# A change to a kernel

A Trainium2 kernel in raw Bass. Each change is traced through the code before it is run; then its result is given, and at the end why.

## The inputs

From the reference program:

~~~python
kernel_name = 'mk_gnn_resnorm_d4_gnn_r8_47b7a5'
~~~

The reference program's inputs, by name, type and shape:

~~~text
x: float32 [12500, 64]
src: int32 [412500]
dst: int32 [412500]
edge_attr_32: float32 [412500, 32]
edge_type_64: int32 [412500]
edge_weight1: float32 [412500, 1]
L0_gnn_basis: float32 [64, 64, 64]
L0_gnn_comp: float32 [64, 64]
L0_gnn_bias: float32 [64]
L0_gnn_res_w: float32 [64, 64]
L0_gnn_res_b: float32 [64]
L0_gnn_gamma: float32 [64]
L0_gnn_beta: float32 [64]
L1_gnn_W1: float32 [64, 128]
L1_gnn_b1: float32 [128]
L1_gnn_W2: float32 [128, 64]
L1_gnn_b2: float32 [64]
L2_gnn_mW1: float32 [160, 128]
L2_gnn_mb1: float32 [128]
L2_gnn_mW2: float32 [128, 64]
L2_gnn_mb2: float32 [64]
L2_gnn_uW1: float32 [128, 128]
L2_gnn_ub1: float32 [128]
L2_gnn_uW2: float32 [128, 64]
L2_gnn_ub2: float32 [64]
~~~

## The kernel

This version passes the check below. Parts that the changes do not touch are left out, as marked.

~~~python
import numpy as np
import concourse.bass as bass
from concourse import mybir
from contextlib import ExitStack
F32 = mybir.dt.float32
I32 = mybir.dt.int32
ALU = mybir.AluOpType
ACT = mybir.ActivationFunctionType
AX = mybir.AxisListType
N = 12500
E = 412500
P = 128
NT = 98
NP = NT * P
LAST = N - (NT - 1) * P
K = 26
EB = K * P
NB = 124
NR = 64
NQ = 7
ACCW = NP + P
GRP = [(g * 4, min(4, NT - g * 4)) for g in range((NT + 3) // 4)]
EPS = 1e-5
def build(nc, x, xT, meta, wgt, efT, base, ident, iota, basis, compT, l0v, res_wT,
          W1, l1b1, W2, l1b2, mW1, mb1, mW2, mb2, uW1, ub1, uW2, ub2, out):
    ctx = ExitStack()
    with ctx:
        def sb(name, shape, dt=F32):
            return ctx.enter_context(nc.sbuf_tensor(name, shape, dt))
        def dram(name, shape, dt=F32):
            return nc.dram_tensor(name, shape, dt).ap()
        Wd = dram("Wd", (NR, 64 * 64))
        Yd = dram("Yd", (NP, NR * 64))
        Td = dram("Td", (NP, 64))
        Ud = dram("Ud", (NP, 64))
        Pd = dram("Pd", (NP, P))
        Qd = dram("Qd", (NP + P, P))
        idt = sb("idt", [P, P])
        io = sb("io", [P, P])
        ones = sb("ones", [P, P])
        basei = sb("basei", [P, NB + 1], I32)
        basef = sb("basef", [P, NB + 1])
        X = sb("X", [P, NT * 64])
        Z = sb("Z", [P, NT * 64])
        deg = sb("deg", [P, NT])
        dinv = sb("dinv", [P, NT])
        st1 = sb("st1", [P, NT])
        st2 = sb("st2", [P, NT])
        acc = sb("acc", [P, ACCW])
        vb = sb("vb", [P, 10 * 128])
        wA = sb("wA", [P, 256])
        wB = sb("wB", [P, 256])
        G = [sb(f"G{j}", [P, K * P]) for j in range(2)]
        OH = [sb(f"OH{j}", [P, K * P]) for j in range(2)]
        mt = [sb(f"mt{j}", [P, 3 * K], I32) for j in range(2)]
        wg = [sb(f"wg{j}", [P, K]) for j in range(2)]
        ix = [sb(f"ix{j}", [P, K], I32) for j in range(2)]
        rel = [sb(f"rel{j}", [P, K]) for j in range(2)]
        epsc = sb("epsc", [P, 1])
        PS = [ctx.enter_context(nc.psum_tensor(f"ps{i}", [P, 512], F32)) for i in range(8)]
# ... lines 61 to 66 left out
        def phase(names, body):
            with ExitStack() as s:
                sems = {n: s.enter_context(nc.semaphore(n)) for n in names}
                body(sems, s.enter_context(nc.Block()), s)
        def chain(eng, sem):
            n = [0]
            def link(ins):
                n[0] += 1
                ins.then_inc(sem, 1)
                eng.wait_ge(sem, n[0])
            return link
# ... lines 78 to 80 left out
        def setup(sm, block, s):
            bas = G[0][0:64, 0:2048], G[1][0:64, 0:2048]
            cT = OH[1][0:64, 0:64]
            ws = OH[0][0:64, 0:2048]
            @block.sync
            def _(e):
                loads = [(X[:, :], x), (idt[:, :], ident), (io[:, :], iota),
                         (basei[:, :], base.to_broadcast([P, NB + 1])),
                         (cT, compT), (bas[0], basis[:, 0:2048]), (bas[1], basis[:, 2048:4096])]
                loads += [(vec(i), l0v[i:i + 1, :].to_broadcast([P, 64])) for i in range(4)]
                loads += [(vec(V_B1, 128), l1b1.to_broadcast([P, 128])), (vec(V_B2), l1b2.to_broadcast([P, 64])),
                          (vec(V_MB1, 128), mb1.to_broadcast([P, 128])), (vec(V_MB2), mb2.to_broadcast([P, 64])),
                          (vec(V_UB2), ub2.to_broadcast([P, 64]))]
                for d, sr in loads:
                    e.dma_start(d, sr).then_inc(sm["l"], 16)
                e.wait_ge(sm["l"], 16 * len(loads))
                e.sem_inc(sm["go"], 1)
                for h in range(2):
                    e.wait_ge(sm["c"], 4 * h + 4)
                    e.dma_start(Wd[:, 2048 * h:2048 * h + 2048], ws).then_inc(sm["w"], 16)
                    e.wait_ge(sm["w"], 16 * (h + 1))
            @block.tensor
            def _(e):
                e.wait_ge(sm["go"], 1)
                for c in range(8):
                    nc.tensor.matmul(PS[c][0:64, :], cT, bas[c // 4][:, (c % 4) * 512:(c % 4) * 512 + 512],
                                     start=True, stop=True).then_inc(sm["m"], 1)
            @block.vector
            def _(e):
                nc.vector.memset(ones[:, :], 1.0)
                nc.vector.memset(epsc[:, :], EPS)
                nc.vector.memset(acc[:, :], 0.0)
                e.wait_ge(sm["go"], 1)
                nc.vector.tensor_copy(basef[:, :], basei[:, :])
                for c in range(8):
                    e.wait_ge(sm["m"], c + 1)
                    if c == 4:
                        e.wait_ge(sm["w"], 16)
                    nc.vector.tensor_copy(ws[:, (c % 4) * 512:(c % 4) * 512 + 512],
                                          PS[c][0:64, :]).then_inc(sm["c"], 1)
        phase(["l", "go", "m", "c", "w"], setup)
        def ytab(sm, block, s):
            xt = s.enter_context(nc.sbuf_tensor("xt", [64, 2, P], F32))
            st = [OH[0], G[0], OH[1], G[1]]
            Wr = Z[0:64, 0:4096]
            H = 2048
            def store(e, t):
                for h in range(2):
                    u = 2 * t + h
                    e.wait_ge(sm["cv"], 2 * (u + 1))
                    e.wait_ge(sm["ca"], 2 * (u + 1))
                    e.dma_start(Yd[t * P:(t + 1) * P, h * H:(h + 1) * H], st[u % 4][:, 0:H]).then_inc(sm[f"y{u % 4}"], 16)
            @block.sync
            def _(e):
                e.dma_start(Wr.rearrange("i (r o) -> i r o", o=64),
                            Wd.rearrange("r (i o) -> i r o", o=64)).then_inc(sm["w"], 16)
                for t in range(NT):
                    if t >= 2:
                        e.wait_ge(sm["m"], 8 * (t - 1))
                    e.dma_start(xt[:, t % 2, :], xT[:, t * P:(t + 1) * P]).then_inc(sm[f"x{t % 2}"], 16)
                    if t >= 1:
                        store(e, t - 1)
                store(e, NT - 1)
                for u in range(4):
                    e.wait_ge(sm[f"y{u}"], 16 * len(range(u, 2 * NT, 4)))
            @block.tensor
            def _(e):
                e.wait_ge(sm["w"], 16)
                for t in range(NT):
                    e.wait_ge(sm[f"x{t % 2}"], 16 * (t // 2 + 1))
                    for c in range(8):
                        if t:
                            e.wait_ge(sm["cv" if c % 2 == 0 else "ca"], 4 * (t - 1) + c // 2 + 1)
                        nc.tensor.matmul(PS[c][:, :], xt[:, t % 2, :], Wr[:, c * 512:(c + 1) * 512],
                                         start=True, stop=True).then_inc(sm["m"], 1)
            def evac(e, par, sem, copy):
                for t in range(NT):
                    for c in range(par, 8, 2):
                        u = 2 * t + c // 4
                        if u >= 4 and c % 4 == par:
                            e.wait_ge(sm[f"y{u % 4}"], 16 * (u // 4))
                        e.wait_ge(sm["m"], 8 * t + c + 1)
                        copy(st[u % 4][:, (c % 4) * 512:(c % 4) * 512 + 512], PS[c][:, :]).then_inc(sm[sem], 1)
            @block.vector
            def _(e):
                evac(e, 0, "cv", nc.vector.tensor_copy)
            @block.scalar
            def _(e):
                evac(e, 1, "ca", lambda d, sr: nc.scalar.activation(d, sr, ACT.Copy))
        phase(["w", "x0", "x1", "m", "cv", "ca", "y0", "y1", "y2", "y3"], ytab)
        def narrow(table, typed):
            F = 65 if typed else 64
            def body(sm, block, s):
                gv = [G[j][:, 0:K * F].rearrange("p (k f) -> p k f", f=F) for j in range(2)]
                oh = [OH[j][:, :].rearrange("p (k n) -> p k n", n=P) for j in range(2)]
                @block.sync
                def _(e):
                    def load(b, j):
                        e.dma_start(mt[j][:, :], meta[b]).then_inc(sm[f"m{j}"], 16)
                        if typed:
                            e.dma_start(wg[j][:, :], wgt[b]).then_inc(sm[f"m{j}"], 16)
                    load(0, 0)
                    with e.Fori(0, NB // 2, 1) as i:
                        for j in range(2):
                            e.wait_ge(sm["acc"], 2 * i + j + 2)
                            load(2 * i + j + 1, 1 - j)
                    for j in range(2):
                        e.wait_ge(sm[f"m{j}"], (32 if typed else 16) * (NB // 2 + 1 - j))
                @block.gpsimd
                def _(e):
                    with e.Fori(0, NB // 2, 1) as i:
                        for j in range(2):
                            e.wait_ge(sm["acc"], 2 * i + j + 1)
                            if typed:
                                e.wait_ge(sm["ix"], 2 * i + j + 1)
                            else:
                                e.wait_ge(sm[f"m{j}"], 16 * i + 16)
                            e.sem_inc(sm["pool"], 1)
                            idx = ix[j] if typed else mt[j]
                            for k in range(K):
                                e.indirect_dma_start(
                                    gv[j][:, k, 0:64], None, table,
                                    bass.IndirectOffsetOnAxis(ap=idx[:, k:k + 1], axis=0)).then_inc(sm[f"g{j}"], 16)
                @block.vector
                def _(e):
                    e.sem_inc(sm["acc"], 2)
                    def prep(b, j, n):
                        e.wait_ge(sm[f"m{j}"], (32 if typed else 16) * n)
                        if typed:
                            nc.vector.scalar_tensor_tensor(out=ix[j][:, :], in0=mt[j][:, 0:K], scalar=float(NR),
                                                           in1=mt[j][:, 2 * K:3 * K], op0=ALU.mult,
                                                           op1=ALU.add).then_inc(sm["ix"], 1)
                        nc.vector.tensor_scalar(rel[j][:, :], mt[j][:, K:2 * K], basef[:, bass.ds(b, 1)], None,
                                                ALU.subtract).then_inc(sm["rel"], 1)
                        e.wait_ge(sm["rel"], b + 1)
                        nc.vector.tensor_tensor(oh[j], bc_t(io[:, :], K, P), bc_f(rel[j][:, :], K, P),
                                                ALU.is_equal).then_inc(sm["oh"], 1)
# ... lines 218 to 221 left out
                    with e.Fori(0, NB // 2, 1) as i:
                        for j in range(2):
# ... lines 224 to 231 left out
                            e.wait_ge(sm["acc"], b + 2)
                            dst = acc[0:F, bass.ds(at, P)]
                            nc.vector.tensor_tensor(dst, dst, PS[j][0:F, 0:P], ALU.add).then_inc(sm["acc"], 1)
                @block.tensor
                def _(e):
                    with e.Fori(0, NB // 2, 1) as i:
                        for j in range(2):
                            e.wait_ge(sm["oh"], 2 * i + j + 1)
                            if typed:
                                e.wait_ge(sm["mul"], 2 * i + j + 1)
                            else:
                                e.wait_ge(sm[f"g{j}"], 16 * K * i + 16 * K)
                            e.wait_ge(sm["acc"], 2 * i + j + 1)
                            for k in range(K):
                                last = nc.tensor.matmul(PS[j][0:F, 0:P], gv[j][:, k, :], oh[j][:, k, :],
                                                        start=(k == 0), stop=(k == K - 1))
                            last.then_inc(sm["pe"], 1)
            phase(["m0", "m1", "g0", "g1", "acc", "ix", "pool", "rel", "oh", "mul", "pe"], body)
        def layer_norm(e, link, src, dst, tmp, sm):
            link(nc.vector.tensor_reduce(st1[:, :], src, AX.X, ALU.add))
            link(nc.vector.tensor_scalar(st1[:, :], st1[:, :], 1.0 / 64, None, ALU.mult))
# ... lines 253 to 269 left out
            def _(e):
                e.dma_start(wA[0:64, 0:64], res_wT).then_inc(sm["w"], 16)
                for g, (t0, n) in enumerate(GRP):
                    if g >= 2:
                        e.wait_ge(sm["pe"], g - 1)
                    e.dma_start(xt[:, g % 2, 0:n * P], xT[:, t0 * P:(t0 + n) * P]).then_inc(sm[f"x{g % 2}"], 16)
# ... lines 276 to 335 left out
            def _(e):
                roots(e, sm, 1, bn[1])
                roots(e, sm, 2, st2[:, :])
                roots(e, sm, 3, dinv[:, :])
# ... lines 340 to 342 left out
                def _(e):
                    e.dma_start(table.rearrange("(t p) f -> p t f", p=P), z3).then_inc(sm["o"], 16)
                    e.wait_ge(sm["o"], 16)
# ... lines 346 to 348 left out
                def _(e):
                    for g, (t0, n) in enumerate(GRP):
                        if g >= 4:
                            e.wait_ge(sm["c"], g - 3)
                        for t in range(n):
                            last = nc.tensor.transpose(PS[g % 4][0:64, t * P:(t + 1) * P], z3[:, t0 + t, :], idt[:, :])
                        last.then_inc(sm["t"], 1)
                @block.vector
                def _(e):
                    nc.vector.memset(acc[0:64, NP:ACCW], 0.0)
                    for g, (t0, n) in enumerate(GRP):
                        e.wait_ge(sm["t"], g + 1)
                        nc.vector.tensor_copy(acc[0:64, t0 * P:(t0 + n) * P], PS[g % 4][0:64, 0:n * P]).then_inc(sm["c"], 1)
# ... lines 362 to 366 left out
            def _(e):
                e.dma_start(wA[0:64, 0:128], W1).then_inc(sm["w"], 16)
                e.dma_start(wB[:, 0:64], W2).then_inc(sm["w"], 16)
# ... lines 370 to 419 left out
            def _(e):
                def relu(g):
                    n = GRP[g][1]
                    e.wait_ge(sm["a"], 2 * g + 2)
                    nc.scalar.activation(hb[g % 2][:, 0:n * P], hb[g % 2][:, 0:n * P], ACT.Relu).then_inc(sm["h"], 1)
                for g, (t0, n) in enumerate(GRP):
                    relu(g)
                    e.wait_ge(sm["t"], g + 1)
                    if g >= 2:
                        e.wait_ge(sm["q"], g - 1)
                    nc.scalar.activation(hT[g % 2][:, 0:n * P], PS[2 + g % 2][:, 0:n * P], ACT.Copy).then_inc(sm["c"], 1)
# ... lines 431 to 434 left out
            def _(e):
                e.dma_start(wA[0:64, 0:128], mW1[0:64, :]).then_inc(sm["w"], 16)
                e.dma_start(wA[0:64, 128:256], mW1[64:128, :]).then_inc(sm["w"], 16)
                for g, (t0, n) in enumerate(GRP):
                    e.wait_ge(sm["ep"], g + 1)
                    e.wait_ge(sm["eq"], g + 1)
                    e.dma_start(Pd[t0 * P:(t0 + n) * P, :].rearrange("(t p) f -> p t f", p=P),
                                pq[g % 2][:, 0:n, 0:128]).then_inc(sm[f"o{g % 2}"], 16)
                    e.dma_start(Qd[t0 * P:(t0 + n) * P, :].rearrange("(t p) f -> p t f", p=P),
                                pq[g % 2][:, 0:n, 128:256]).then_inc(sm[f"o{g % 2}"], 16)
                e.wait_ge(sm["zq"], 1)
                e.dma_start(Qd[NP:NP + P, :], G[0][:, 0:P]).then_inc(sm["oz"], 16)
                e.wait_ge(sm["oz"], 16)
                e.wait_ge(sm["o0"], 32 * 13)
                e.wait_ge(sm["o1"], 32 * 12)
# ... lines 450 to 499 left out
            def _(e):
                roots(e, sm, 1, st2[:, :])
                def xcopy(g):
                    n = GRP[g][1]
                    e.wait_ge(sm["xt"], g + 1)
                    nc.scalar.activation(xT2[g % 2][:, 0:n * P], PS[g % 2][0:64, 0:n * P], ACT.Copy).then_inc(sm["xc"], 1)
                for g, (t0, n) in enumerate(GRP):
                    xcopy(g)
                    e.wait_ge(sm["pp"], 2 * g + 1)
                    if g >= 2:
                        e.wait_ge(sm[f"o{g % 2}"], 32 * (g // 2))
                    b = PS[2 + g % 2][:, 0:n * P].rearrange("p (t f) -> p t f", f=P)
                    nc.scalar.activation(pq[g % 2][:, 0:n, 0:128], b, ACT.Copy).then_inc(sm["ep"], 1)
        def wide(sm, block, s):
            oh = [OH[j][:, :].rearrange("p (k n) -> p k n", n=P) for j in range(2)]
            gv = [G[j][:, :].rearrange("p (k n) -> p k n", n=P) for j in range(2)]
            ef = [s.enter_context(nc.sbuf_tensor(f"ef{j}", [P, 8 * P], F32)) for j in range(2)]
            qw = [s.enter_context(nc.sbuf_tensor(f"qw{j}", [P, P], F32)) for j in range(2)]
            hid = Z[:, 0:1536].rearrange("p (a n) -> p a n", a=3)
            oT = Z[:, 1536:2560].rearrange("p (a n) -> p a n", a=2)
            CH = [list(range(4 * q, min(4 * q + 4, K))) for q in range(NQ)]
            @block.sync
            def _(e):
                for r in range(4):
                    e.dma_start(wA[32 * r:32 * r + 32, 0:128], mW1[128:160, :]).then_inc(sm["w"], 16)
                def load(b, j):
                    e.dma_start(mt[j][:, :], meta[b]).then_inc(sm[f"m{j}"], 16)
                    e.dma_start(ef[j][:, :], efT[b]).then_inc(sm[f"f{j}"], 16)
                    at = e.value_load(basei[0:1, bass.ds(b, 1)], min_val=0, max_val=N - 1)
                    e.dma_start(qw[j][:, :], Qd[bass.ds(at, P), :]).then_inc(sm[f"f{j}"], 16)
                load(0, 0)
                with e.Fori(0, NB // 2, 1) as i:
                    for j in range(2):
                        e.wait_ge(sm["acc"], 2 * i + j + 2)
                        load(2 * i + j + 1, 1 - j)
                for j in range(2):
                    e.wait_ge(sm[f"m{j}"], 16 * (NB // 2 + 1 - j))
                    e.wait_ge(sm[f"f{j}"], 32 * (NB // 2 + 1 - j))
            @block.gpsimd
            def _(e):
                with e.Fori(0, NB // 2, 1) as i:
                    for j in range(2):
                        e.wait_ge(sm["acc"], 2 * i + j + 1)
                        e.wait_ge(sm[f"m{j}"], 16 * i + 16)
                        e.sem_inc(sm["pool"], 1)
                        for k in range(K):
                            e.indirect_dma_start(gv[j][:, k, :], None, Pd,
                                                 bass.IndirectOffsetOnAxis(ap=mt[j][:, k:k + 1], axis=0)
                                                 ).then_inc(sm[f"g{j}"], 16)
            @block.vector
            def _(e):
                e.sem_inc(sm["acc"], 2)
                def prep(b, j, n):
                    e.wait_ge(sm[f"m{j}"], 16 * n)
                    nc.vector.tensor_scalar(rel[j][:, :], mt[j][:, K:2 * K], basef[:, bass.ds(b, 1)], None,
                                            ALU.subtract).then_inc(sm["rel"], 1)
                    e.wait_ge(sm["rel"], b + 1)
                    nc.vector.tensor_tensor(oh[j], bc_t(io[:, :], K, P), bc_f(rel[j][:, :], K, P),
                                            ALU.is_equal).then_inc(sm["oh"], 1)
                prep(0, 0, 1)
                with e.Fori(0, NB // 2, 1) as i:
                    for j in range(2):
# ... lines 562 to 573 left out
                        e.wait_ge(sm["acc"], b + 2)
                        dst = acc[:, bass.ds(at, P)]
                        nc.vector.tensor_tensor(dst, dst, PS[4 + j][:, 0:P], ALU.add).then_inc(sm["acc"], 1)
            @block.scalar
            def _(e):
                with e.Fori(0, NB // 2, 1) as i:
                    for j in range(2):
                        b = 2 * i + j
                        def tr(q):
                            n = len(CH[q]) * P
                            e.wait_ge(sm["tr"], NQ * b + q + 1)
                            if q >= 2:
                                e.wait_ge(sm["pre"], NQ * b + q - 1)
                            nc.scalar.activation(oT[:, q % 2, 0:n], PS[q % 2][:, 0:n], ACT.Copy).then_inc(sm["oT"], 1)
                        tr(0)
                        for q, ch in enumerate(CH):
                            if q + 1 < NQ:
                                tr(q + 1)
                            n = len(ch) * P
                            e.wait_ge(sm["hp"], NQ * b + q + 1)
                            nc.scalar.activation(hid[:, q % 3, 0:n], hid[:, q % 3, 0:n], ACT.Relu).then_inc(sm["hd"], 1)
            @block.tensor
            def _(e):
                e.wait_ge(sm["w"], 64)
                with e.Fori(0, NB // 2, 1) as i:
                    for j in range(2):
                        b = 2 * i + j
                        def tr(q):
                            for c, k in enumerate(CH[q]):
                                last = nc.tensor.transpose(PS[q % 2][:, c * P:(c + 1) * P], oh[j][:, k, :], idt[:, :])
                            last.then_inc(sm["tr"], 1)
                        def agg(q):
                            e.wait_ge(sm["hd"], NQ * b + q + 1)
                            for c, k in enumerate(CH[q]):
                                last = nc.tensor.matmul(PS[4 + j][:, 0:P], hid[:, q % 3, c * P:(c + 1) * P], oh[j][:, k, :],
                                                        start=(k == 0), stop=(k == K - 1))
                            last.then_inc(sm["ag"], 1)
                        e.wait_ge(sm["oh"], b + 1)
                        e.wait_ge(sm[f"f{j}"], 32 * i + 32)
                        e.wait_ge(sm["acc"], b + 1)
                        tr(0)
                        tr(1)
# ... lines 616 to 628 left out
                            if q:
                                agg(q - 1)
                        agg(NQ - 1)
        def dense2(sm, block, s):
            cat = [OH[0][:, 512 * q:512 * q + 512].rearrange("p (t f) -> p t f", f=P) for q in range(2)]
            cT = [OH[1][:, 512 * q:512 * q + 512] for q in range(2)]
            uh = [OH[0][:, 1024 + 512 * q:1536 + 512 * q] for q in range(2)]
# ... lines 636 to 638 left out
            NG = len(GRP)
            @block.sync
            def _(e):
                for d, sr in ((mW, mW2), (wA[:, 0:128], uW1), (u2, uW2), (ubc, ub1)):
                    e.dma_start(d, sr).then_inc(sm["w"], 16)
                e.wait_ge(sm["fin"], 1)
                e.dma_start(out.rearrange("p t f -> p t f"), z3).then_inc(sm["o"], 16)
                e.wait_ge(sm["o"], 16)
# ... lines 647 to 741 left out
        def clear(sm, block, s):
            @block.vector
            def _(e):
                nc.vector.memset(acc[:, :], 0.0)
# ... lines 746 to 751 left out
        narrow(Ud, False)
        phase(["w", "ep", "eq", "o0", "o1", "oz", "zq", "pe", "ev", "ln", "xt", "xc", "pp", "d", "v", "r"], dense1b)
        phase([], clear)
        phase(["w", "m0", "m1", "f0", "f1", "g0", "g1", "acc", "pool", "rel", "oh", "pre", "ag", "hp", "tr", "oT", "hd"], wide)
        phase(["w", "fin", "o", "p1", "p2", "p3", "p4", "c1", "c2", "c3", "c4", "d", "v", "r"], dense2)
def _blocks(a, fill):
    full = np.full(((NB + 1) * EB,), fill, a.dtype)
    full[:E] = a.reshape(-1)
    return full.reshape(NB + 1, K, P).transpose(0, 2, 1)
def kernel(**inputs):
    import concourse.bacc as _bacc
    from concourse.bass_utils import run_bass_kernel_spmd as _run
    g = {k: np.asarray(v) for k, v in inputs.items()}
    src, dst, typ = (_blocks(g[n], f) for n, f in (("src", 0), ("dst", 1 << 20), ("edge_type_64", 0)))
    xp = np.zeros((NP, 64), np.float32)
    xp[:N] = g["x"]
    ef = np.zeros(((NB + 1), 32 * P, 32), np.float32)
    src_ef = np.zeros(((NB + 1) * EB, 32), np.float32)
    src_ef[:E] = g["edge_attr_32"]
    ef[:, 0:EB] = src_ef.reshape(NB + 1, EB, 32)
    base = np.zeros((1, NB + 1), np.int32)
    base[0, :NB] = g["dst"][::EB]
    arrays = {
        "x": xp.reshape(NT, P, 64).transpose(1, 0, 2).reshape(P, NT * 64),
        "xT": xp.T,
        "meta": np.concatenate([src, dst, typ], axis=2),
        "wgt": _blocks(g["edge_weight1"], 0),
        "efT": ef.reshape(NB + 1, 2, 4, 4, P, 32).transpose(0, 2, 5, 1, 3, 4).reshape(NB + 1, P, 8 * P),
        "base": base,
        "ident": np.eye(P, dtype=np.float32),
        "iota": np.tile(np.arange(P, dtype=np.float32), (P, 1)),
# ... lines 783 to 801 left out
    for name, a in arrays.items():
        a = np.ascontiguousarray(a)
        feed[f"in_{name}"] = a
        args[name] = nc.dram_tensor(f"in_{name}", a.shape, mybir.dt.from_np(a.dtype), kind="ExternalInput").ap()
    args["out"] = nc.dram_tensor("out_0", (P, NT, 64), F32, kind="ExternalOutput").ap()
# ... lines 807 to 811 left out
~~~

## The check

Each version is built for the chip and then run in the instruction-level simulator with its race detector on. The run must end, and the outputs must be finite and agree with the reference within bounds. A version can fail by a data race, a semaphore race, a deadlock, NaN or inf, wrong values, a read of memory that it has not written, or a refusal by the build. The simulator fills memory that was never written with NaN and refuses most reads of bytes that still belong to an earlier tile.

## Change 1, to the kernel above

~~~diff
--- before.py
+++ after.py
@@ -4,6 +4,7 @@
 from contextlib import ExitStack
 F32 = mybir.dt.float32
 I32 = mybir.dt.int32
+BF16 = mybir.dt.bfloat16
 ALU = mybir.AluOpType
 ACT = mybir.ActivationFunctionType
 AX = mybir.AxisListType
@@ -19,6 +20,8 @@
 NR = 64
 NQ = 7
 ACCW = NP + P
+NPAD = NB * EB - E
+FAR = 1 << 20
 GRP = [(g * 4, min(4, NT - g * 4)) for g in range((NT + 3) // 4)]
 EPS = 1e-5
 def build(nc, x, xT, meta, wgt, efT, base, ident, iota, basis, compT, l0v, res_wT,
@@ -35,6 +38,7 @@
         Ud = dram("Ud", (NP, 64))
         Pd = dram("Pd", (NP, P))
         Qd = dram("Qd", (NP + P, P))
+        Ad = dram("Ad", (NP + P, P))
         idt = sb("idt", [P, P])
         io = sb("io", [P, P])
         ones = sb("ones", [P, P])
@@ -43,6 +47,8 @@
         X = sb("X", [P, NT * 64])
         Z = sb("Z", [P, NT * 64])
         deg = sb("deg", [P, NT])
+        flagi = sb("flagi", [1, 1], I32)
+        pcol = sb("pcol", [P, 1])
         dinv = sb("dinv", [P, NT])
         st1 = sb("st1", [P, NT])
         st2 = sb("st2", [P, NT])
@@ -68,6 +74,23 @@
             with ExitStack() as s:
                 sems = {n: s.enter_context(nc.semaphore(n)) for n in names}
                 body(sems, s.enter_context(nc.Block()), s)
+        PASS, used = {}, []
+        def edge_phase(body):
+            names = ["sa", "sb", "st", "sv", "su", "sn", "sz", "sl", "sq", "sr", "sx", "sw", "sk",
+                     "m0", "m1", "acc", "ix", "pool", "rel", "oh", "mul", "pe",
+                     "w", "f0", "f1", "pre", "ag", "hp", "tr", "oT", "hd"]
+            if PASS:
+                with nc.Block() as block:
+                    @block.sync
+                    def _(e):
+                        for n in names:
+                            e.sem_clear(PASS[n])
+            else:
+                PASS.update({n: ctx.enter_context(nc.semaphore("p_" + n)) for n in names})
+            with ExitStack() as s:
+                own = {n: ctx.enter_context(nc.semaphore(f"p{len(used)}_{n}")) for n in ("g0", "g1", "sg", "sc")}
+                used.append(own)
+                body(PASS | own, s.enter_context(nc.Block()), s)
         def chain(eng, sem):
             n = [0]
             def link(ins):
@@ -84,7 +107,7 @@
             ws = OH[0][0:64, 0:2048]
             @block.sync
             def _(e):
-                loads = [(X[:, :], x), (idt[:, :], ident), (io[:, :], iota),
+                loads = [(pcol[:, :], iota[0:1, :].rearrange("a b -> b a")), (X[:, :], x), (idt[:, :], ident), (io[:, :], iota),
                          (basei[:, :], base.to_broadcast([P, NB + 1])),
                          (cT, compT), (bas[0], basis[:, 0:2048]), (bas[1], basis[:, 2048:4096])]
                 loads += [(vec(i), l0v[i:i + 1, :].to_broadcast([P, 64])) for i in range(4)]
@@ -109,7 +132,6 @@
             def _(e):
                 nc.vector.memset(ones[:, :], 1.0)
                 nc.vector.memset(epsc[:, :], EPS)
-                nc.vector.memset(acc[:, :], 0.0)
                 e.wait_ge(sm["go"], 1)
                 nc.vector.tensor_copy(basef[:, :], basei[:, :])
                 for c in range(8):
@@ -120,10 +142,21 @@
                                           PS[c][0:64, :]).then_inc(sm["c"], 1)
         phase(["l", "go", "m", "c", "w"], setup)
         def ytab(sm, block, s):
-            xt = s.enter_context(nc.sbuf_tensor("xt", [64, 2, P], F32))
+            def loc(name, shape, dt=F32):
+                return s.enter_context(nc.sbuf_tensor(name, shape, dt))
+            xt = [loc(f"xt{q}", [P, 4 * P]) for q in range(2)]
+            xr = loc("xr", [P, 4 * P])
+            xh = loc("xh", [P, 4 * P], BF16)
+            xA = [loc(f"xA{q}", [P, 4 * P], BF16) for q in range(2)]
+            xB = [loc(f"xB{q}", [P, 4 * P], BF16) for q in range(2)]
+            R = [loc(f"R{q}", [P, 4096], BF16) for q in range(3)]
             st = [OH[0], G[0], OH[1], G[1]]
-            Wr = Z[0:64, 0:4096]
+            Wr = Z[:, 0:4096]
+            da = acc[:, 0:NB * K]
+            di = acc[:, NB * K:2 * NB * K].bitcast(I32)
+            cnt = st1[:, 0:1]
             H = 2048
+            LO, HI = slice(0, 64), slice(64, P)
             def store(e, t):
                 for h in range(2):
                     u = 2 * t + h
@@ -132,27 +165,66 @@
                     e.dma_start(Yd[t * P:(t + 1) * P, h * H:(h + 1) * H], st[u % 4][:, 0:H]).then_inc(sm[f"y{u % 4}"], 16)
             @block.sync
             def _(e):
-                e.dma_start(Wr.rearrange("i (r o) -> i r o", o=64),
-                            Wd.rearrange("r (i o) -> i r o", o=64)).then_inc(sm["w"], 16)
+                for h in (LO, HI):
+                    e.dma_start(Wr[h, :].rearrange("i (r o) -> i r o", o=64),
+                                Wd.rearrange("r (i o) -> i r o", o=64)).then_inc(sm["w"], 16)
+                def load(g):
+                    t0, n = GRP[g]
+                    if g >= 2:
+                        e.wait_ge(sm["sp"], 7 * (g - 1))
+                    for h in (LO, HI):
+                        e.dma_start(xt[g % 2][h, 0:n * P], xT[:, t0 * P:(t0 + n) * P]).then_inc(sm[f"x{g % 2}"], 16)
+                load(0)
+                load(1)
+                for b in range(NB):
+                    e.dma_start(di[:, b * K:(b + 1) * K], meta[b, :, K:2 * K]).then_inc(sm["d"], 16)
                 for t in range(NT):
-                    if t >= 2:
-                        e.wait_ge(sm["m"], 8 * (t - 1))
-                    e.dma_start(xt[:, t % 2, :], xT[:, t * P:(t + 1) * P]).then_inc(sm[f"x{t % 2}"], 16)
-                    if t >= 1:
-                        store(e, t - 1)
-                store(e, NT - 1)
+                    if t % 4 == 2 and t // 4 + 2 < len(GRP):
+                        load(t // 4 + 2)
+                    store(e, t)
                 for u in range(4):
                     e.wait_ge(sm[f"y{u}"], 16 * len(range(u, 2 * NT, 4)))
+            @block.gpsimd
+            def _(e):
+                link = chain(e, sm["sp"])
+                for g, (t0, n) in enumerate(GRP):
+                    a = slice(0, n * P)
+                    e.wait_ge(sm[f"x{g % 2}"], 32 * (g // 2 + 1))
+                    if g >= 2:
+                        e.wait_ge(sm["m"], 8 * (GRP[g - 2][0] + 4))
+                    v = xt[g % 2]
+                    link(nc.gpsimd.tensor_copy(xA[g % 2][LO, a], v[LO, a]))
+                    link(nc.gpsimd.tensor_copy(xB[g % 2][LO, a], v[LO, a]))
+                    link(nc.gpsimd.tensor_copy(xh[HI, a], v[HI, a]))
+                    link(nc.gpsimd.tensor_tensor(xr[HI, a], v[HI, a], xh[HI, a], ALU.subtract))
+                    link(nc.gpsimd.tensor_copy(xA[g % 2][HI, a], xr[HI, a]))
+                    link(nc.gpsimd.tensor_tensor(xr[HI, a], xr[HI, a], xA[g % 2][HI, a], ALU.subtract))
+                    link(nc.gpsimd.tensor_copy(xB[g % 2][HI, a], xr[HI, a]))
+                e.wait_ge(sm["d"], 16 * NB)
+                d3 = di.rearrange("p (b k) -> p b k", k=K)
+                a3 = da.rearrange("p (b k) -> p b k", k=K)
+                link(nc.gpsimd.tensor_copy(a3, d3))
+                link(nc.gpsimd.tensor_tensor(a3, a3, basef[:, 0:NB].unsqueeze(2).to_broadcast([P, NB, K]), ALU.subtract))
+                link(nc.gpsimd.tensor_scalar(da, da, 63.5, None, ALU.subtract))
+                link(nc.gpsimd.tensor_tensor(da, da, da, ALU.mult))
+                link(nc.gpsimd.tensor_scalar(da, da, 4100.0, None, ALU.is_gt))
+                e.sem_inc(sm["fl"], 1)
             @block.tensor
             def _(e):
-                e.wait_ge(sm["w"], 16)
+                e.wait_ge(sm["ws"], 1)
                 for t in range(NT):
-                    e.wait_ge(sm[f"x{t % 2}"], 16 * (t // 2 + 1))
+                    e.wait_ge(sm["sp"], 7 * (t // 4 + 1))
+                    q, a = (t // 4) % 2, slice((t % 4) * P, (t % 4 + 1) * P)
                     for c in range(8):
                         if t:
                             e.wait_ge(sm["cv" if c % 2 == 0 else "ca"], 4 * (t - 1) + c // 2 + 1)
-                        nc.tensor.matmul(PS[c][:, :], xt[:, t % 2, :], Wr[:, c * 512:(c + 1) * 512],
-                                         start=True, stop=True).then_inc(sm["m"], 1)
+                        o = slice(c * 512, (c + 1) * 512)
+                        nc.tensor.matmul(PS[c][:, :], xA[q][:, a], R[0][:, o], start=True, stop=False)
+                        nc.tensor.matmul(PS[c][:, :], xA[q][:, a], R[1][:, o], start=False, stop=False)
+                        nc.tensor.matmul(PS[c][:, :], xB[q][:, a], R[2][:, o], start=False,
+                                         stop=True).then_inc(sm["m"], 1)
+                e.wait_ge(sm["fc"], 1)
+                nc.tensor.matmul(PS[0][:, 0:1], ones[:, :], cnt, start=True, stop=True).then_inc(sm["fm"], 1)
             def evac(e, par, sem, copy):
                 for t in range(NT):
                     for c in range(par, 8, 2):
@@ -163,18 +235,35 @@
                         copy(st[u % 4][:, (c % 4) * 512:(c % 4) * 512 + 512], PS[c][:, :]).then_inc(sm[sem], 1)
             @block.vector
             def _(e):
+                link = chain(e, sm["v"])
+                e.wait_ge(sm["w"], 32)
+                t = G[0][:, 0:3328]
+                for c in range(2):
+                    o = slice(c * H, (c + 1) * H)
+                    link(nc.vector.tensor_copy(R[0][:, o], Wr[:, o]))
+                    link(nc.vector.tensor_copy(R[2][HI, o], Wr[HI, o]))
+                    link(nc.vector.tensor_tensor(G[c][:, 0:H], Wr[:, o], R[0][:, o], ALU.subtract))
+                    link(nc.vector.tensor_copy(R[1][:, o], G[c][:, 0:H]))
+                    link(nc.vector.tensor_tensor(G[c][LO, 0:H], G[c][LO, 0:H], R[1][LO, o], ALU.subtract))
+                    link(nc.vector.tensor_copy(R[2][LO, o], G[c][LO, 0:H]))
+                e.sem_inc(sm["ws"], 1)
                 evac(e, 0, "cv", nc.vector.tensor_copy)
+                e.wait_ge(sm["fl"], 1)
+                nc.vector.tensor_reduce(cnt, da, AX.X, ALU.add).then_inc(sm["fc"], 1)
+                e.wait_ge(sm["fm"], 1)
+                nc.vector.tensor_scalar(flagi[:, :], PS[0][0:1, 0:1], float(NPAD), None, ALU.subtract)
+                e.wait_ge(sm["fc"], 1)
+                nc.vector.memset(acc[:, :], 0.0)
             @block.scalar
             def _(e):
                 evac(e, 1, "ca", lambda d, sr: nc.scalar.activation(d, sr, ACT.Copy))
-        phase(["w", "x0", "x1", "m", "cv", "ca", "y0", "y1", "y2", "y3"], ytab)
+        phase(["w", "ws", "x0", "x1", "sp", "d", "v", "fl", "fc", "fm", "m", "cv", "ca", "y0", "y1", "y2", "y3"], ytab)
         def narrow(table, typed):
             F = 65 if typed else 64
             def body(sm, block, s):
                 gv = [G[j][:, 0:K * F].rearrange("p (k f) -> p k f", f=F) for j in range(2)]
                 oh = [OH[j][:, :].rearrange("p (k n) -> p k n", n=P) for j in range(2)]
-                @block.sync
-                def _(e):
+                def sync(e):
                     def load(b, j):
                         e.dma_start(mt[j][:, :], meta[b]).then_inc(sm[f"m{j}"], 16)
                         if typed:
@@ -186,8 +275,7 @@
                             load(2 * i + j + 1, 1 - j)
                     for j in range(2):
                         e.wait_ge(sm[f"m{j}"], (32 if typed else 16) * (NB // 2 + 1 - j))
-                @block.gpsimd
-                def _(e):
+                def gpsimd(e):
                     with e.Fori(0, NB // 2, 1) as i:
                         for j in range(2):
                             e.wait_ge(sm["acc"], 2 * i + j + 1)
@@ -201,8 +289,7 @@
                                 e.indirect_dma_start(
                                     gv[j][:, k, 0:64], None, table,
                                     bass.IndirectOffsetOnAxis(ap=idx[:, k:k + 1], axis=0)).then_inc(sm[f"g{j}"], 16)
-                @block.vector
-                def _(e):
+                def vector(e):
                     e.sem_inc(sm["acc"], 2)
                     def prep(b, j, n):
                         e.wait_ge(sm[f"m{j}"], (32 if typed else 16) * n)
@@ -232,8 +319,7 @@
                             e.wait_ge(sm["acc"], b + 2)
                             dst = acc[0:F, bass.ds(at, P)]
                             nc.vector.tensor_tensor(dst, dst, PS[j][0:F, 0:P], ALU.add).then_inc(sm["acc"], 1)
-                @block.tensor
-                def _(e):
+                def tensor(e):
                     with e.Fori(0, NB // 2, 1) as i:
                         for j in range(2):
                             e.wait_ge(sm["oh"], 2 * i + j + 1)
@@ -246,7 +332,149 @@
                                 last = nc.tensor.matmul(PS[j][0:F, 0:P], gv[j][:, k, :], oh[j][:, k, :],
                                                         start=(k == 0), stop=(k == K - 1))
                             last.then_inc(sm["pe"], 1)
-            phase(["m0", "m1", "g0", "g1", "acc", "ix", "pool", "rel", "oh", "mul", "pe"], body)
+                choose(sm, block, {"sync": sync, "gpsimd": gpsimd, "vector": vector, "tensor": tensor},
+                       general(sm, table, typed, False))
+            edge_phase(body)
+        def choose(sm, block, fast, slow):
+            engines = {"sync": block.sync, "gpsimd": block.gpsimd, "vector": block.vector,
+                       "tensor": block.tensor, "scalar": block.scalar}
+            for name in engines:
+                def run(e, name=name):
+                    v = e.value_load(flagi[0:1, 0:1], min_val=0, max_val=NB * EB)
+                    with e.If(v == 0):
+                        if name in fast:
+                            fast[name](e)
+                    with e.Else():
+                        if name in slow:
+                            slow[name](e)
+                engines[name](run)
+        def general(sm, table, typed, wide):
+            F = P if wide else 65 if typed else 64
+            FG = P if wide else 64
+            L = 10
+            msg, cur, Qg, new = (G[0][:, P * q:P * (q + 1)] for q in range(4))
+            S, LT, dB, tmp = (G[1][:, P * q:P * (q + 1)] for q in range(4))
+            dF, wS, cN, oF, efc, back = (G[1][:, 600:601], G[1][:, 601:602], G[1][:, 602:603], G[1][:, 603:604],
+                                         G[1][0:32, 640:768], G[1][:, 768:896])
+            mI, iS, iD, iO = (G[1][:, 610 + 4 * q:611 + 4 * q + 2 * (q == 0)].bitcast(I32) for q in range(4))
+            zero = OH[0][:, 0:3168]
+            def chunks(e, f):
+                with e.Fori(0, NB, 1) as b:
+                    with e.Fori(0, K, 1) as k:
+                        f(b, k, b * K + k)
+            def tiles(e, f):
+                with e.Fori(0, NT, 1) as t:
+                    f(t)
+            def sync(e):
+                e.wait_ge(sm["sz"], 1)
+                for q in range(4):
+                    e.dma_start(Ad.rearrange("(p a) f -> p (a f)", p=P)[:, 3168 * q:3168 * (q + 1)], zero).then_inc(sm["sw"], 16)
+                if wide:
+                    e.dma_start(wA[0:32, 0:128], mW1[128:160, :]).then_inc(sm["sw"], 16)
+                else:
+                    e.sem_inc(sm["sw"], 16)
+                def f(b, k, c):
+                    e.wait_ge(sm["sk"], c + 1)
+                    e.dma_start(mI, meta[b].rearrange("p (s k) -> p s k", k=K)[:, :, bass.ds(k, 1)],
+                                allow_slow_non_contiguous=True).then_inc(sm["sa"], 16)
+                    e.dma_start(wS, wgt[b][:, bass.ds(k, 1)], allow_slow_non_contiguous=True).then_inc(sm["sa"], 16)
+                    e.dma_start(efc, efT[b, bass.ds(k, 1)].rearrange("a f n -> (a f) n")).then_inc(sm["sa"], 16)
+                chunks(e, f)
+                e.wait_ge(sm["sk"], NB * K + 1)
+                def g(t):
+                    e.wait_ge(sm["sx"], t + 1)
+                    e.dma_start(back, Ad[bass.ds(t * P, P), :]).then_inc(sm["sl"], 16)
+                tiles(e, g)
+                e.wait_ge(sm["sl"], NT * 16)
+            def gpsimd(e):
+                e.sem_inc(sm["sk"], 1)
+                e.wait_ge(sm["sw"], 16 * 5)
+                e.wait_ge(sm["sx"], 1)
+                def f(b, k, c):
+                    e.wait_ge(sm["sb"], c + 1)
+                    e.sem_inc(sm["sq"], 1)
+                    e.indirect_dma_start(msg[:, 0:FG], None, table,
+                                         bass.IndirectOffsetOnAxis(ap=iS, axis=0)).then_inc(sm["sg"], 16)
+                    e.indirect_dma_start(cur, None, Ad, bass.IndirectOffsetOnAxis(ap=iD, axis=0)).then_inc(sm["sg"], 16)
+                    if wide:
+                        e.indirect_dma_start(Qg, None, Qd, bass.IndirectOffsetOnAxis(ap=iD, axis=0)).then_inc(sm["sg"], 16)
+                    e.wait_ge(sm["sn"], c + 1)
+                    e.sem_inc(sm["sq"], 1)
+                    e.indirect_dma_start(Ad, bass.IndirectOffsetOnAxis(ap=iO, axis=0), new, None).then_inc(sm["sc"], 16)
+                    e.wait_ge(sm["sc"], c * 16 + 16)
+                    e.sem_inc(sm["sk"], 1)
+                chunks(e, f)
+            def tensor(e):
+                def f(b, k, c):
+                    e.wait_ge(sm["sb"], c + 1)
+                    if wide:
+                        e.wait_ge(sm["sa"], c * 48 + 48)
+                        nc.tensor.matmul(PS[1][:, 0:P], efc, wA[0:32, 0:128], start=True, stop=True)
+                    nc.tensor.transpose(PS[0][:, 0:P], dB, idt[:, :]).then_inc(sm["st"], 1)
+                    e.wait_ge(sm["sv"], c + 1)
+                    nc.tensor.matmul(PS[2][:, 0:P], S, msg, start=True, stop=True).then_inc(sm["su"], 1)
+                if wide:
+                    e.wait_ge(sm["sw"], 16 * 5)
+                chunks(e, f)
+                def g(t):
+                    e.wait_ge(sm["sl"], t * 16 + 16)
+                    nc.tensor.transpose(PS[3][:, 0:P], back, idt[:, :]).then_inc(sm["st"], 1)
+                tiles(e, g)
+            def vector(e):
+                ready = chain(e, sm["sz"])
+                ready(nc.vector.memset(zero, 0.0))
+                ready(nc.vector.memset(msg, 0.0))
+                if typed:
+                    ready(nc.vector.memset(msg[:, 64:65], 1.0))
+                ready(nc.vector.tensor_scalar(LT, io[:, :], pcol[:, :], None, ALU.is_lt))
+                e.sem_inc(sm["sx"], 1)
+                def f(b, k, c):
+                    n = [0]
+                    def link(ins):
+                        n[0] += 1
+                        ins.then_inc(sm["sr"], 1)
+                        e.wait_ge(sm["sr"], c * L + n[0])
+                    e.wait_ge(sm["sa"], c * 48 + 48)
+                    if typed:
+                        nc.vector.scalar_tensor_tensor(out=iS, in0=mI[:, 0:1], scalar=float(NR), in1=mI[:, 2:3],
+                                                       op0=ALU.mult, op1=ALU.add)
+                    else:
+                        nc.vector.tensor_copy(iS, mI[:, 0:1])
+                    link(nc.vector.tensor_scalar(dF, mI[:, 1:2], float(NP), None, ALU.min))
+                    link(nc.vector.tensor_copy(iD, dF))
+                    nc.vector.tensor_copy(dB, dF.to_broadcast([P, P])).then_inc(sm["sb"], 1)
+                    e.wait_ge(sm["st"], c + 1)
+                    link(nc.vector.tensor_scalar(S, PS[0][:, 0:P], dF, None, ALU.is_equal))
+                    link(nc.vector.tensor_tensor(tmp, S, LT, ALU.mult))
+                    link(nc.vector.tensor_reduce(cN, tmp, AX.X, ALU.add))
+                    link(nc.vector.tensor_scalar(cN, cN, 0.0, None, ALU.is_gt))
+                    link(nc.vector.scalar_tensor_tensor(out=oF, in0=pcol[:, :], scalar=float(NP), in1=dF,
+                                                        op0=ALU.add, op1=ALU.subtract))
+                    link(nc.vector.tensor_tensor(oF, oF, cN, ALU.mult))
+                    link(nc.vector.tensor_tensor(iO, oF, dF, ALU.add))
+                    e.wait_ge(sm["sg"], c * (48 if wide else 32) + (48 if wide else 32))
+                    if wide:
+                        nc.vector.tensor_tensor(msg, msg, Qg, ALU.add).then_inc(sm["sq"], 1)
+                        e.wait_ge(sm["st"], c + 1)
+                        nc.vector.tensor_tensor(tmp, PS[1][:, 0:P], msg, ALU.add)
+                        link(nc.vector.tensor_scalar(cN, cN, 0.0, None, ALU.add))
+                        nc.vector.tensor_scalar(msg, tmp, 0.0, None, ALU.max).then_inc(sm["sv"], 1)
+                    elif typed:
+                        link(nc.vector.tensor_scalar(cN, cN, 0.0, None, ALU.add))
+                        nc.vector.tensor_scalar(msg[:, 0:64], msg[:, 0:64], wS, None, ALU.mult).then_inc(sm["sv"], 1)
+                    else:
+                        link(nc.vector.tensor_scalar(cN, cN, 0.0, None, ALU.add))
+                        nc.vector.tensor_copy(tmp, msg).then_inc(sm["sv"], 1)
+                    assert n[0] == L, n[0]
+                    e.wait_ge(sm["su"], c + 1)
+                    nc.vector.tensor_tensor(new, cur, PS[2][:, 0:P], ALU.add).then_inc(sm["sn"], 1)
+                chunks(e, f)
+                def g(t):
+                    e.wait_ge(sm["st"], t + (NB * K + 1))
+                    dst = acc[0:F, bass.ds(t * P, P)]
+                    nc.vector.tensor_tensor(dst, dst, PS[3][0:F, 0:P], ALU.add).then_inc(sm["sx"], 1)
+                tiles(e, g)
+            return {"sync": sync, "gpsimd": gpsimd, "tensor": tensor, "vector": vector}
         def layer_norm(e, link, src, dst, tmp, sm):
             link(nc.vector.tensor_reduce(st1[:, :], src, AX.X, ALU.add))
             link(nc.vector.tensor_scalar(st1[:, :], st1[:, :], 1.0 / 64, None, ALU.mult))
@@ -518,13 +746,16 @@
             hid = Z[:, 0:1536].rearrange("p (a n) -> p a n", a=3)
             oT = Z[:, 1536:2560].rearrange("p (a n) -> p a n", a=2)
             CH = [list(range(4 * q, min(4 * q + 4, K))) for q in range(NQ)]
-            @block.sync
-            def _(e):
+            EFL = [(32 * (q % 4), 4 * q, 4 * (q // 4), len(CH[q])) for q in range(NQ)]
+            FW = 16 * (NQ + 1)
+            def sync(e):
                 for r in range(4):
                     e.dma_start(wA[32 * r:32 * r + 32, 0:128], mW1[128:160, :]).then_inc(sm["w"], 16)
                 def load(b, j):
                     e.dma_start(mt[j][:, :], meta[b]).then_inc(sm[f"m{j}"], 16)
-                    e.dma_start(ef[j][:, :], efT[b]).then_inc(sm[f"f{j}"], 16)
+                    for r, k0, c0, n in EFL:
+                        e.dma_start(ef[j][r:r + 32, c0 * P:(c0 + n) * P].rearrange("f (c n) -> f c n", n=P),
+                                    efT[b, k0:k0 + n].rearrange("c f n -> f c n")).then_inc(sm[f"f{j}"], 16)
                     at = e.value_load(basei[0:1, bass.ds(b, 1)], min_val=0, max_val=N - 1)
                     e.dma_start(qw[j][:, :], Qd[bass.ds(at, P), :]).then_inc(sm[f"f{j}"], 16)
                 load(0, 0)
@@ -534,9 +765,8 @@
                         load(2 * i + j + 1, 1 - j)
                 for j in range(2):
                     e.wait_ge(sm[f"m{j}"], 16 * (NB // 2 + 1 - j))
-                    e.wait_ge(sm[f"f{j}"], 32 * (NB // 2 + 1 - j))
-            @block.gpsimd
-            def _(e):
+                    e.wait_ge(sm[f"f{j}"], FW * (NB // 2 + 1 - j))
+            def gpsimd(e):
                 with e.Fori(0, NB // 2, 1) as i:
                     for j in range(2):
                         e.wait_ge(sm["acc"], 2 * i + j + 1)
@@ -546,8 +776,7 @@
                             e.indirect_dma_start(gv[j][:, k, :], None, Pd,
                                                  bass.IndirectOffsetOnAxis(ap=mt[j][:, k:k + 1], axis=0)
                                                  ).then_inc(sm[f"g{j}"], 16)
-            @block.vector
-            def _(e):
+            def vector(e):
                 e.sem_inc(sm["acc"], 2)
                 def prep(b, j, n):
                     e.wait_ge(sm[f"m{j}"], 16 * n)
@@ -574,8 +803,7 @@
                         e.wait_ge(sm["acc"], b + 2)
                         dst = acc[:, bass.ds(at, P)]
                         nc.vector.tensor_tensor(dst, dst, PS[4 + j][:, 0:P], ALU.add).then_inc(sm["acc"], 1)
-            @block.scalar
-            def _(e):
+            def scalar(e):
                 with e.Fori(0, NB // 2, 1) as i:
                     for j in range(2):
                         b = 2 * i + j
@@ -592,8 +820,7 @@
                             n = len(ch) * P
                             e.wait_ge(sm["hp"], NQ * b + q + 1)
                             nc.scalar.activation(hid[:, q % 3, 0:n], hid[:, q % 3, 0:n], ACT.Relu).then_inc(sm["hd"], 1)
-            @block.tensor
-            def _(e):
+            def tensor(e):
                 e.wait_ge(sm["w"], 64)
                 with e.Fori(0, NB // 2, 1) as i:
                     for j in range(2):
@@ -609,7 +836,7 @@
                                                         start=(k == 0), stop=(k == K - 1))
                             last.then_inc(sm["ag"], 1)
                         e.wait_ge(sm["oh"], b + 1)
-                        e.wait_ge(sm[f"f{j}"], 32 * i + 32)
+                        e.wait_ge(sm[f"f{j}"], FW * i + FW)
                         e.wait_ge(sm["acc"], b + 1)
                         tr(0)
                         tr(1)
@@ -629,6 +856,8 @@
                             if q:
                                 agg(q - 1)
                         agg(NQ - 1)
+            choose(sm, block, {"sync": sync, "gpsimd": gpsimd, "vector": vector, "tensor": tensor, "scalar": scalar},
+                   general(sm, Pd, False, True))
         def dense2(sm, block, s):
             cat = [OH[0][:, 512 * q:512 * q + 512].rearrange("p (t f) -> p t f", f=P) for q in range(2)]
             cT = [OH[1][:, 512 * q:512 * q + 512] for q in range(2)]
@@ -752,7 +981,7 @@
         narrow(Ud, False)
         phase(["w", "ep", "eq", "o0", "o1", "oz", "zq", "pe", "ev", "ln", "xt", "xc", "pp", "d", "v", "r"], dense1b)
         phase([], clear)
-        phase(["w", "m0", "m1", "f0", "f1", "g0", "g1", "acc", "pool", "rel", "oh", "pre", "ag", "hp", "tr", "oT", "hd"], wide)
+        edge_phase(wide)
         phase(["w", "fin", "o", "p1", "p2", "p3", "p4", "c1", "c2", "c3", "c4", "d", "v", "r"], dense2)
 def _blocks(a, fill):
     full = np.full(((NB + 1) * EB,), fill, a.dtype)
@@ -762,13 +991,11 @@
     import concourse.bacc as _bacc
     from concourse.bass_utils import run_bass_kernel_spmd as _run
     g = {k: np.asarray(v) for k, v in inputs.items()}
-    src, dst, typ = (_blocks(g[n], f) for n, f in (("src", 0), ("dst", 1 << 20), ("edge_type_64", 0)))
+    src, dst, typ = (_blocks(g[n], f) for n, f in (("src", 0), ("dst", FAR), ("edge_type_64", 0)))
     xp = np.zeros((NP, 64), np.float32)
     xp[:N] = g["x"]
-    ef = np.zeros(((NB + 1), 32 * P, 32), np.float32)
-    src_ef = np.zeros(((NB + 1) * EB, 32), np.float32)
-    src_ef[:E] = g["edge_attr_32"]
-    ef[:, 0:EB] = src_ef.reshape(NB + 1, EB, 32)
+    ef = np.zeros(((NB + 1) * EB, 32), np.float32)
+    ef[:E] = g["edge_attr_32"]
     base = np.zeros((1, NB + 1), np.int32)
     base[0, :NB] = g["dst"][::EB]
     arrays = {
@@ -776,7 +1003,7 @@
         "xT": xp.T,
         "meta": np.concatenate([src, dst, typ], axis=2),
         "wgt": _blocks(g["edge_weight1"], 0),
-        "efT": ef.reshape(NB + 1, 2, 4, 4, P, 32).transpose(0, 2, 5, 1, 3, 4).reshape(NB + 1, P, 8 * P),
+"efT": ef.reshape(NB + 1, K, P, 32).transpose(0, 1, 3, 2),
         "base": base,
         "ident": np.eye(P, dtype=np.float32),
         "iota": np.tile(np.arange(P, dtype=np.float32), (P, 1)),
~~~

### Trace

1. Hunks in order.
 - Constants `BF16`, `NPAD`, `FAR`. DRAM `Ad`. SBUF `flagi` [1,1] int32 and `pcol` [P,1].
 - `edge_phase`: 31 persistent semaphores in `PASS`, cleared on later uses, plus four own ones per use.
 - `setup`: one more load for `pcol`; the `acc` memset is removed.
 - `ytab`: matmul on bf16 pieces (`xA`, `xB`, `R`), `Wr` on 128 partitions, a GpSimd stream, an out-of-window count through `acc`, `st1` and PS[0], the flag, and a late memset of `acc`.
 - `narrow`: bodies become functions and go through `choose`; `general` is the alternative path.
 - `wide`: `ef` arrives in seven DMAs, with `FW` per load. Host: `efT` is [NB+1, K, 32, P].

2. The bf16 arithmetic. `xA` holds h (LO) and mid (HI); `xB` holds h (LO) and low (HI). `R[0]` is Wh on both halves, `R[1]` is Wm on both, `R[2]` is Wl (LO) and Wh (HI). The products are h·Wh + mid·Wh, h·Wm + mid·Wm, and h·Wl + low·Wh. The omitted products are of order 2^-24 or below, so fp32 quality stays. LO and HI of `Wr` hold the same matrix because `for h in (LO, HI)` loads it twice, and `wait_ge(sm["w"], 32)` covers both DMAs.

3. PSUM flags: `start=True, stop=False`, then `start=False`, then `start=False, stop=True`, all on PS[c] for one c before the next. One group is open in a bank at a time. The PSUM page of the Trainium skill has the first matmul clear the bits and the rest accumulate, which is what this order needs. Both operands are bf16 and the output is fp32 of 512 columns, one bank.

4. Can the tensor engine read pieces before they exist? Group g needs `sm["sp"] >= 7 * (t // 4 + 1)`: t=0 waits 7, t=4 waits 14, t=97 waits 175. GpSimd makes seven links per group over 25 groups, 175, then five for the flag. Each link waits on itself, so the in-place chains on `xr` are ordered. `ws` is raised after twelve chained vector steps.

5. Can a buffer be overwritten early? `xA[g % 2]` is rewritten at g=2 after m ≥ 8·(0+4) = 32, which is tiles 0 to 3 done; at g=24 after m ≥ 8·(88+4) = 736, tiles through 91. The increment rides on the third matmul, the one that reads `xB`, so both are free. `xt[g % 2]` is reloaded after sp ≥ 7·(g-1), all seven links of group g-2. Loads on one x semaphore are two DMAs, waited as 32 each round.

6. Could sync stall the ring? It issues load(0), load(1), 124 meta copies, then tiles. At t=2 it does load(2), needing sp ≥ 7, which needs only group 0. At t=90, load(24) needs sp ≥ 161, group 22, which needs m ≥ 8·(80+4) = 672, tiles to 83; stores through tile 89 have already been reached. At t=94, index 25 is not below `len(GRP)`=25. The cycle does not close.

7. Staging conflict: the vector prep uses G[0] and G[1] as scratch, and both are evacuation targets. Evacuation on either engine needs `m` ≥ 1, the first matmul needs `ws`, and `ws` follows the last `link`. Ordered. `Z` and `OH` have no other user then.

8. The count. `da` is acc columns 0–3223 and `di` 3224–6447, below 12672. An in-window difference 0..127 gives at most 63.5² = 4032.25; -1 or 128 gives 4160.25; the threshold is 4100. Padding at 2^20 is counted: 124·3328 − 412500 = 172 = `NPAD`, subtracted. With windows that fit, as the original relies on, the flag is 0. All 124 meta DMAs are awaited by `16 * NB`; `basef` comes from setup.

9. Is PS[0] still being read when the count matmul writes it? It waits `fc`, carried by a vector reduce issued after vector's last copy of PS[0]; the PSUM page says the vector queue is strict FIFO and that an engine-attached update fires on completion. The scalar engine owns only odd banks. `tensor_scalar` reads PS[0] after `fm`. `acc` is zeroed after `fc`, so the reduce has read `da`; GpSimd finished before `fl`. Removing the setup memset leaves no gap, as the first edge phase follows ytab.

10. `flagi` is written with no increment. Its readers are in a later `Block`. The same hand-over carries the `acc` memset in `clear` to the following phase, so the boundary must order it. All five engines load one value and take the same branch.

11. Semaphores in `edge_phase`. Fast `narrow` uses m0, m1, acc, ix, pool, rel, oh, mul, pe (in `names`) and g0, g1 (own). Fast `wide` adds w, f0, f1, pre, ag, hp, tr, oT, hd: all present. Could a late DMA increment land after a clear? m0/m1 and f0/f1 are awaited at sync's end, w by tensor at 64; g0/g1 are never cleared. The clear sits in its own `Block`, before the body's `Block`, so no wait is live.

12. `wide` loads. Old placement: row 32·(q%4)+f, column 512·(q//4)+128·c. `EFL` gives r=32·(q%4), c0=4·(q//4): q=0 (0,0,0,4), q=4 (0,16,4,4), q=6 (64,24,4,2). Same bytes. Per load, seven plus `qw` is eight DMAs, 128 = FW. Sync's last waits are 128·63 for f0 and 128·62 for f1; loads number 63 and 62. Columns 768–1023 of rows 64–95 and rows 96–127 of the upper half are no longer written. Whether lines 616–628 read them is left out; k stops at 25, and the shown loops use `len(ch) * P`.

13. Space in bytes: persistent tensors sum to about 166,644 per partition; ytab locals are 4096+2048+1024+2048+2048+24576 = 35,840. Total 202,484 against about 208 KiB, leaving about 10 KiB. It fits.

14. The build of `general`, which need not run. Its pieces of G[1] are S, LT, dB, tmp at 0–511, scalars at 600–603, indices at 610–622, `efc` 640–767, `back` 768–895: disjoint. Engines and memories are legal: GpSimd touches no PSUM, DMAs are SBUF/DRAM, vector has at most one PSUM input. The one oddity is `mI` [P,3] against a [P,3,1] source; counts are equal at 3 per partition, and the Trainium skill does not say whether that shape is refused. The `pcol` load is one 4-byte element per partition from a contiguous row.

15. Weighing. No certain fault was met. The riskiest new access is the count matmul into PS[0], closed by `e.wait_ge(sm["fc"], 1)` behind vector's copies. The remaining doubt is a builder refusal in the unused `general` path. The forecast is a pass.

Verdict before the run: it passes the check (chance of passing: 73 in 100).

### Result

The version passed the check.

## Why change 1 passed

A near version deadlocked:

~~~text
DeadlockException: Deadlock detected!
simulate(): machine quiescent with 5 timeline(s) still parked — deadlock:
  The program has branches, so an instruction said to be still to come may never run.
  Core 0: PL is stuck at I-8498 (DMACopy, kernel.py:287): it waits for descriptor-ring space: Sem139 is 832 and must be >= 26624.
  Core 0: SP is stuck at I-13879 (FusedRegOps, just before kernel.py:266): p_acc (Sem140) is 6 and must be >= 7. DVE I-8726 (TensorTensor, kernel.py:319) adds 1 on each pass of its loop, and DVE is stuck in that loop at I-8725; 7 more instructions would add to it.
[cut]
~~~

From that version to this one (the hunks that bear on the fault; 4 others are left out):

~~~diff
--- before.py
+++ after.py
@@ -75,8 +75,8 @@
                 sems = {n: s.enter_context(nc.semaphore(n)) for n in names}
                 body(sems, s.enter_context(nc.Block()), s)
-        PASS = {}
+        PASS, used = {}, []
         def edge_phase(body):
-            names = ["sa", "sb", "st", "sg", "sv", "su", "sn", "sc", "sz", "sl", "sq", "sr", "sx", "sw",
-                     "m0", "m1", "g0", "g1", "acc", "ix", "pool", "rel", "oh", "mul", "pe",
+            names = ["sa", "sb", "st", "sv", "su", "sn", "sz", "sl", "sq", "sr", "sx", "sw", "sk",
+                     "m0", "m1", "acc", "ix", "pool", "rel", "oh", "mul", "pe",
                      "w", "f0", "f1", "pre", "ag", "hp", "tr", "oT", "hd"]
             if PASS:
@@ -89,5 +89,7 @@
                 PASS.update({n: ctx.enter_context(nc.semaphore("p_" + n)) for n in names})
             with ExitStack() as s:
-                body(PASS, s.enter_context(nc.Block()), s)
+                own = {n: ctx.enter_context(nc.semaphore(f"p{len(used)}_{n}")) for n in ("g0", "g1", "sg", "sc")}
+                used.append(own)
+                body(PASS | own, s.enter_context(nc.Block()), s)
         def chain(eng, sem):
             n = [0]
~~~

The easiest place to break is the reuse of semaphores between edge phases. `e.sem_clear(PASS[n])` zeroes every name in `names`, and `g0`, `g1`, `sg`, `sc` carry Pool indirect DMAs.

In the near version those four were in `names`. Its message has PL waiting for descriptor-ring space: Sem139 is 832 and must be >= 26624. One round of gathers adds 26·16 = 416, so 832 is two rounds since the clear. A full pass adds 62·416 = 25792, and 25792 + 832 = 26624. The ring's count therefore ran on across the clear while the semaphore restarted. Sem139 is likely `g1`, the name just before `acc` (Sem140). Stalled gathers leave `p_acc` at 6, and SP waits for 7.

The passing code takes `own` semaphores from `ctx` for each use, `p{len(used)}_{n}`, and never clears them. Each starts at zero with no earlier pass behind it. The cleared ones carry compute increments, `sem_inc` or DMAs not issued from Pool. The `sc` to `sk` change lets `sk` be cleared while `sc` stays on the DMA; the `general` path's part of this is not run in the printed message.

The deciding rule, that ring space is tracked through a running count of the DMA's semaphore, comes from the message. The Trainium skill describes the rings but not this rule.

On a chip. No chip run of this version is shown, and a pass in the simulator leaves that open.

The trace in hindsight. The forecast was right. Step 11 came nearest: "g0/g1 are never cleared" is the protecting fact, but it was used only to check that names exist and that no late increment follows a clear. Descriptor-ring space was not considered, so the reason for `own` was missed. Step 10 rested on a guess about the `Block` boundary and step 14 on one about the builder accepting `mI`; step 12 left lines 616 to 628 open. The pass settles these for the checker: the build accepted the unused path, and neither the `flagi` hand-over nor the unwritten part of `ef` failed.

To carry over. When a change clears semaphores for reuse across phases, check whether any of them counts DMAs issued from Pool, like the indirect ones here, since in this simulator the descriptor-ring wait kept the earlier pass's total; one cure, as here, is to give such DMAs their own semaphore for each use, never cleared.
